# A change to a kernel

A Trainium2 kernel in raw Bass. Each change is traced through the code before it is run; then its result is given, and at the end why.

## The inputs

From the reference program:

~~~python
kernel_name = 'mk_prb_d1_jaxref_r4_4993da'
_drawn_inputs = setup_inputs
def setup_inputs(seed: int=0):
    np.random.seed(seed)
    _w = jnp.asarray
    def _L0_attn_setup():
        import jax, jax.numpy as jnp
        import numpy as np
        EMBED_DIM = 256
        NUM_HEADS = 16
        HEAD_DIM = EMBED_DIM // NUM_HEADS
        LN_EPS = 1e-05
        def _layernorm(x, g, b):
            mu = jnp.mean(x, axis=-1, keepdims=True)
            var = jnp.mean(jnp.square(x - mu), axis=-1, keepdims=True)
            return (x - mu) * jax.lax.rsqrt(var + LN_EPS) * g + b
        key = jax.random.key(seed)
        ks = jax.random.split(key, 5)
        N, L, C = (32, 577, EMBED_DIM)
        x = jax.random.normal(ks[0], (N, L, C), dtype=jnp.float32)
        ln1_g = jnp.ones((C,), dtype=jnp.float32)
        ln1_b = jnp.zeros((C,), dtype=jnp.float32)
        w_in = jax.random.normal(ks[1], (3 * C, C), dtype=jnp.float32) * C ** (-0.5)
        b_in = jax.random.normal(ks[2], (3 * C,), dtype=jnp.float32) * 0.02
        w_out = jax.random.normal(ks[3], (C, C), dtype=jnp.float32) * C ** (-0.5)
        b_out = jax.random.normal(ks[4], (C,), dtype=jnp.float32) * 0.02
        return {'x': x, 'ln1_g': ln1_g, 'ln1_b': ln1_b, 'w_in': w_in, 'b_in': b_in, 'w_out': w_out, 'b_out': b_out}
    _L0_attn_in = _L0_attn_setup()
    def _L0_ffn_setup():
        import jax, jax.numpy as jnp
        import numpy as np
        EMB = 256
        FF = 4 * EMB
        def _ternary(w):
            scale = jnp.maximum(jnp.mean(jnp.abs(w)), 1e-08)
            w_t = jnp.clip(jnp.round(w / scale), -1.0, 1.0)
            return w + jax.lax.stop_gradient(w_t - w)
        key = jax.random.key(seed)
        kx, k1, k2, kb1, kb2 = jax.random.split(key, 5)
        x = jax.random.normal(kx, (4, 512, EMB), dtype=jnp.float32)
        lim1 = 1.0 / np.sqrt(EMB)
        lim2 = 1.0 / np.sqrt(FF)
        W1 = jax.random.uniform(k1, (FF, EMB), jnp.float32, -lim1, lim1)
        b1 = jax.random.uniform(kb1, (FF,), jnp.float32, -lim1, lim1)
        W2 = jax.random.uniform(k2, (EMB, FF), jnp.float32, -lim2, lim2)
        b2 = jax.random.uniform(kb2, (EMB,), jnp.float32, -lim2, lim2)
        return {'x': x, 'W1': W1, 'b1': b1, 'W2': W2, 'b2': b2}
    _L0_ffn_in = _L0_ffn_setup()
    _d = {'L0_attn_x': _L0_attn_in['x'], 'L0_attn_ln1_g': _L0_attn_in['ln1_g'], 'L0_attn_ln1_b': _L0_attn_in['ln1_b'], 'L0_attn_w_in': _L0_attn_in['w_in'], 'L0_attn_b_in': _L0_attn_in['b_in'], 'L0_attn_w_out': _L0_attn_in['w_out'], 'L0_attn_b_out': _L0_attn_in['b_out'], 'L0_ffn_W1': _L0_ffn_in['W1'], 'L0_ffn_b1': _L0_ffn_in['b1'], 'L0_ffn_W2': _L0_ffn_in['W2'], 'L0_ffn_b2': _L0_ffn_in['b2']}
    _x0 = _d['L0_attn_x']
    _d['L0_attn_x'] = jax.random.normal(jax.random.fold_in(jax.random.key(seed), 1), (2, 2048, 256), dtype=_x0.dtype)
    del _x0
    return _d
def setup_inputs(seed=0):
    import zlib
    import numpy as np
    out = dict(_drawn_inputs(seed))
    spreads = {'L0_attn_ln1_g': (1.0, 0.6), 'L0_attn_ln1_b': (0.0, 0.8)}
    factors = {'L0_attn_w_in': 8.0,
     'L0_attn_b_in': 8.0,
     'L0_attn_w_out': 8.0,
     'L0_attn_b_out': 64.0,
     'L0_ffn_b1': 25.32,
     'L0_ffn_b2': 64.0}
    for name, (base, spread) in spreads.items():
        noise = np.random.default_rng([zlib.crc32(name.encode()), seed]).standard_normal(out[name].shape)
        drawn = base * np.exp(spread * noise) if base else spread * noise
        out[name] = jnp.asarray(drawn.astype(out[name].dtype))
    for name, factor in factors.items():
        out[name] = (out[name] * factor).astype(out[name].dtype)
    return out
~~~

## The kernel

This version passes the check below. Parts that the changes do not touch are left out, as marked.

~~~python
from contextlib import ExitStack
import concourse.bass as bass
from concourse import mybir
F32 = mybir.dt.float32
BF16 = mybir.dt.bfloat16
ALU = mybir.AluOpType
ACT = mybir.ActivationFunctionType
AX = mybir.AxisListType
ds = bass.ds
P = 128
EPS = 1e-5
BANK = 512
KEY_PARTS = (0, 1, 2, 0, 1, 0)
QRY_PARTS = (0, 0, 0, 1, 1, 2)
AHEAD = 2
ROT = 3
def wait(eng, sem, value):
    if not isinstance(value, int) or value > 0:
        eng.wait_ge(sem, value)
def attention_ffn(nc, x, ln_g, ln_b, wq_t, wv_t, wo_t, bq, bv, bo, w1_t, b1, w2_t, b2, ident, out):
    NB, L, C = x.shape
    FF = w1_t.shape[1]
    D = 16
    H = C // D
    NH = NB * H
    KC = C // P
    KF = FF // P
    NBLK = L // P
    NCH = L // BANK
    TG = BANK // P
    NT = NB * L // P
    NG = NT // TG
    GB = NG // NB
    HC = P // D
    NHALF = 2 * NBLK
    NE = NBLK * NCH
    SPLIT = len(KEY_PARTS) * D
    KROWS = SPLIT + 2
    W = 2 * BANK
    SCALE = 1.0 / float(D) ** 0.5
    assert NCH == 4 and NB == 2 and NH > 2 * ROT
    x_v = x.rearrange("b (g t p) c -> (b g) p t c", t=TG, p=P)
    out_v = out.rearrange("b (g t p) c -> (b g) p t c", t=TG, p=P)
    q_dram = nc.dram_tensor("q_parts", (3, C, NB * L), BF16, kind="Internal").ap()
    o_dram = nc.dram_tensor("o_heads", (NH, NCH, 2 * D, BANK), F32, kind="Internal").ap()
    r_dram = nc.dram_tensor("o_recip", (NH, NCH, BANK), F32, kind="Internal").ap()
    ctx = ExitStack()
    with ctx:
        def sb(name, shape, dt=F32):
            return ctx.enter_context(nc.sbuf_tensor(name, shape, dt))
        def sem(name):
            return ctx.enter_context(nc.semaphore(name))
# ... lines 53 to 59 stand in the diff
        bq_col = sb("bq_col", [P, KC]); b1_col = sb("b1_col", [P, KF])
        bv_row = sb("bv_row", [P, C]); bo_row = sb("bo_row", [P, C]); b2_row = sb("b2_row", [P, C])
        bias_row = sb("bias_row", [P, C])
        wabs = sb("wabs", [P, 2]); thr = sb("thr", [P, 2]); half = sb("half", [P, 2]); nhalf = sb("nhalf", [P, 2])
        expo = sb("minus_half", [P, TG])
        xin = sb("xin", [P, TG, C]); xn = sb("xn", [P, TG, C]); zn = sb("zn", [P, TG, C])
        stats = sb("stats", [P, TG, 6]); mv = sb("mean_var", [P, TG, 2])
        carrier = sb("wait_carrier", [P, 1])
        eps = sb("eps", [P, TG])
        veps = sb("var_eps", [P, TG]); rstd = sb("rstd", [P, TG])
        x1 = sb("x1", [P, KC, BANK], BF16); x2 = sb("x2", [P, KC, BANK], BF16); x3 = sb("x3", [P, KC, BANK], BF16)
        xr = sb("x_rest", [P, KC, BANK])
        zt = sb("zt", [P, KC, BANK])
# ... lines 73 to 79 stand in the diff
        key = [sb(f"key{i}", [P, L], BF16) for i in range(ROT)]
        qry = [sb(f"qry{i}", [P, L], BF16) for i in range(ROT)]
        vst = sb("v_ones", [P, NBLK, 2 * D])
        prob = [w1, w2]
        part_max = sb("part_max", [P, NBLK, 2]); neg_max = sb("neg_max", [P, NBLK])
        max_split = sb("max_split", [P, 2, NBLK], BF16)
        max_rows = sb("max_rows", [2 * NBLK, P], BF16)
        o_sb = xin[:, 0:2, :].rearrange("p t c -> p (t c)")
        sums, rsum = ([z[0:H * NCH, 2 * b:2 * b + 2, :].rearrange("p t c -> p (t c)") for b in range(NB)]
                      for z in (xn, zn))
        ot = [hid[:, KC * i:KC * (i + 1), :] for i in range(2)]
        rb = [hid[:, KC * (i + 2):KC * (i + 3), :] for i in range(2)]
        on = [xr, qf]
        y = [z[:, :, :].rearrange("p k (t c) -> p (k t) c", c=C) for z in (zt, qr)]
        ps = ctx.enter_context(nc.psum_tensor("ps", [P, 8 * BANK], F32))
        def bank(b, n=1):
            return ps[:, b * BANK:(b + n) * BANK]
        tr_x = [bank(0), bank(1)]
        tr_z = [bank(2), bank(3)]
        pq = [bank(4), bank(5)]
# ... lines 100 to 115 stand in the diff
        s_b = sem("pass_b"); s_e = sem("exp_done"); s_vs = sem("v_staged"); s_pv = sem("pv_done")
        s_o = sem("o_evacuated"); s_os = sem("o_stored")
# ... lines 118 to 125 stand in the diff
            blk, half_ = a // 2, a % 2
            for j in range(2):
                col = half_ * W + j * BANK
                mm = eng.matmul(pa[n][:, j * BANK:(j + 1) * BANK], key[v][0:SPLIT, blk * P:(blk + 1) * P],
                                qry[v][0:SPLIT, col:col + BANK], start=True, stop=True)
            mm.then_inc(s_a, 1)
        def max_transpose(eng, h):
            eng.wait_ge(s_m, 3 * h + 3)
            wait(eng, s_mc, h)
            eng.transpose(pm[0:2 * NBLK, 0:P], max_split[:, :, :].rearrange("p s k -> p (s k)"), idb[:, :]).then_inc(s_mt, 1)
        def pv_block(eng, h, kb):
            eng.wait_ge(s_e, NE * h + NCH * (kb + 1))
            if kb % (NBLK // 2) == 0:
                eng.wait_ge(s_vs, 2 * h + 1 + kb // (NBLK // 2))
            if kb == 0:
                wait(eng, s_o, h)
            for c in range(NCH):
                mm = eng.matmul(pv[32 * c:32 * c + 2 * D, :], vst[:, kb, :],
# ... lines 144 to 168 stand in the diff
                    if blk == 0:
                        eng.wait_ge(s_ld[(k + ahead) % ROT], 96 * (j + (k + ahead) // ROT + 1))
                    a_half(eng, h + ahead, (k + ahead) % ROT, 2 * blk)
                    a_half(eng, h + ahead, (k + ahead) % ROT, 2 * blk + 1)
                if kb == NBLK - AHEAD and left >= 1:
                    max_transpose(eng, h + 1)
            if left == 0:
                pv_block(eng, h, NBLK - 1)
# ... lines 177 to 202 stand in the diff
                sp.dma_start(key[v][0:3 * D, :], src).then_inc(s_ld[v], 16)
                sp.dma_start(key[v][3 * D:5 * D, :], src[0:2]).then_inc(s_ld[v], 16)
                sp.dma_start(key[v][5 * D:6 * D, :], src[0]).then_inc(s_ld[v], 16)
                at = 0
                for part, times in ((0, 3), (1, 2), (2, 1)):
                    one = src[part:part + 1].to_broadcast((times, D, L)) if times > 1 else src[part]
                    sp.dma_start(qry[v][at * D:(at + times) * D, :], one).then_inc(s_ld[v], 16)
                    at += times
            def max_rows_in(h, v):
                sp.wait_ge(s_mc, h + 1)
                sp.dma_start(qry[v][SPLIT:KROWS, :].rearrange("s (k p) -> s k p", p=P), max_rows[:, :]).then_inc(s_mr, 16)
# ... lines 214 to 222 stand in the diff
            def sp_head(h, i):
                sp.wait_ge(s_b, NE * h)
                load_head(h + 2, (i + 2) % ROT)
                store_o(h - 1)
                max_rows_in(h + 1, (i + 1) % ROT)
            n_it = (NH - 3) // ROT
            with sp.Fori(0, n_it) as j:
                for u in range(ROT):
                    sp_head(j * ROT + (u + 1), u + 1)
            for h in range(1 + n_it * ROT, NH):
                if h + 2 < NH:
                    sp_head(h, h)
                else:
                    store_o(h - 1)
                    if h + 1 < NH:
                        max_rows_in(h + 1, (h + 1) % ROT)
            def spread_recip(b):
                sp.dma_start(sums[b], o_dram[b * H:(b + 1) * H, :, D, :].rearrange("h c n -> (h c) n")).then_inc(s_sl, 16)
# ... lines 241 to 248 stand in the diff
                        h0 = b * H + k * HC
                        sp.dma_start(ot[c % 2][:, k, :], o_dram[ds(h0, HC), c, 0:D, :]).then_inc(s_ol[c % 2], 16)
                        sp.dma_start(rb[c % 2][:, k, :],
# ... lines 252 to 273 stand in the diff
                    pool.wait_ge(s_rs, 4 * g + 2 * n + 1)
                    pool.tensor_tensor(rstd[:, :], veps[:, :], expo[:, :], ALU.pow).then_inc(s_rs, 1)
                for t in range(TG):
# ... lines 277 to 292 stand in the diff
                pool.tensor_copy(vst[:, k0:k0 + NBLK // 2, 0:D],
                                 v_all[:, ds(b * NBLK + k0, NBLK // 2), ds(hh * D, D)]).then_inc(s_vs, 1)
# ... lines 295 to 300 stand in the diff
                    pool.wait_ge(s_pv, NBLK * h - NBLK // 2 * (1 - n))
                    stage(h, n)
# ... lines 303 to 331 stand in the diff
                    last = dve.bn_stats(stats[:, t, :], src[:, t, :])
                last.then_inc(s_ln, 1)
                dve.wait_ge(s_ln, base + 1)
                dve.memset(carrier[:, :], 0.0)
                for t in range(TG):
                    last = dve.bn_aggr(mv[:, t, :], stats[:, t, :])
                last.then_inc(s_ln, 1)
                dve.wait_ge(s_ln, base + 2)
                dve.wait_ge(s_rs, 4 * g + 2 * n + 2)
                for t in range(TG):
                    last = dve.tensor_scalar(dst[:, t, :], src[:, t, :], mv[:, t, 0:1], rstd[:, t:t + 1],
# ... lines 343 to 370 stand in the diff
                for k in range(KC):
                    dve.wait_ge(s_q2, KC * g + k + 1)
                    dve.tensor_tensor(qp[:, k, 2, :], qr[:, k, :], qp[:, k, 1, :], ALU.subtract).then_inc(s_q3, 1)
                for t in range(TG):
# ... lines 375 to 387 stand in the diff
                dve.wait_ge(s_m, 3 * h + 1)
# ... lines 389 to 397 stand in the diff
            def add_resid(g, i, stored):
                wait(dve, s_out[i], 16 * stored)
                for t in range(0, TG, 2):
                    dve.wait_ge(s_y, 2 * g + t // 2 + 1)
                    dve.tensor_tensor(y[i][:, t:t + 2, :], py[t // 2].rearrange("p (t c) -> p t c", t=2),
                                      resid[:, ds(g * TG + t, 2), :], ALU.add).then_inc(s_yd, 1)
            def normalise(b, first):
                for c in range(NCH):
                    g = b * NCH + c
                    if first and c == 2:
                        recip(1)
                    dve.wait_ge(s_ol[c % 2], 32 * KC * (b * NCH // 2 + c // 2 + 1))
                    wait(dve, s_y, 2 * (g - 1))
                    for k in range(KC):
                        dve.tensor_tensor(on[c % 2][:, k, :], ot[c % 2][:, k, :], rb[c % 2][:, k, :],
                                          ALU.mult).then_inc(s_on, 1)
                    if c > 0 or not first:
                        add_resid(g - 1, (c - 1) % 2, b * (NCH // 2) + (c - 1) // 2)
            recip(0)
            normalise(0, True)
            with dve.Fori(1, NB) as b:
                normalise(b, False)
# ... lines 420 to 430 stand in the diff
                    act.wait_ge(s_xr, KC * g + k + 1)
                    act.activation(x2[:, k, :], xr[:, k, :], ACT.Copy).then_inc(s_x2, 1)
                if not first:
                    ffn_out(g - 1)
                    act.wait_ge(s_q3, KC * g)
                    act.wait_ge(s_qs, 16 * KC * g)
                for k in range(KC):
                    act.wait_ge(s_q, KC * g + k + 1)
                    act.activation(qf[:, k, :], pq[k], ACT.Identity, bias=bq_col[:, k:k + 1]).then_inc(s_qa, 1)
                    act.activation(qp[:, k, 0, :], pq[k], ACT.Identity, bias=bq_col[:, k:k + 1]).then_inc(s_qa, 1)
# ... lines 441 to 455 stand in the diff
                group(g, False)
            ffn_out(NG - 1)
            def evacuate(h):
                act.wait_ge(s_pv, NBLK * (h + 1))
                wait(act, s_os, 16 * h)
                act.activation(o_sb, pv, ACT.Copy).then_inc(s_o, 1)
            def copy_max(h):
                act.wait_ge(s_mt, h + 1)
                wait(act, s_mr, 16 * h)
                act.activation(max_rows[:, :], pm[0:2 * NBLK, 0:P], ACT.Copy).then_inc(s_mc, 1)
            def head(h, first=False, last=False):
                for kb in range(NBLK):
                    for c in range(NCH):
# ... lines 469 to 475 stand in the diff
                    if kb == NBLK - AHEAD and not last:
                        copy_max(h + 1)
            copy_max(0)
            head(0, first=True)
            with act.Fori(1, NH - 1) as h:
                head(h)
            head(NH - 1, last=True)
            evacuate(NH - 1)
            with act.Fori(0, NB) as b:
                for c in range(NCH):
                    g = b * NCH + c
                    act.wait_ge(s_yd, 2 * (g + 1))
# ... lines 488 to 538 stand in the diff
                        mm = pe.matmul(pq[t // 2][:, (t % 2) * C:(t % 2 + 1) * C], zt[:, k, t * P:(t + 1) * P],
                                       wv[:, k, :], start=(k == 0), stop=(k == KC - 1))
# ... lines 541 to 562 stand in the diff
                for k in range(1, ROT + 1):
# ... lines 564 to 569 stand in the diff
                    pe.wait_ge(s_on, KC * (g + 1))
                    for t in range(TG):
                        if t % 2 == 0:
                            wait(pe, s_yd, 2 * g + t // 2 - 1)
                        for k in range(KC):
                            mm = pe.matmul(py[t // 2][:, (t % 2) * C:(t % 2 + 1) * C], on[c % 2][:, k, t * P:(t + 1) * P],
                                           wo[:, k, :], start=(k == 0), stop=(k == KC - 1))
                        if t % 2:
                            mm.then_inc(s_y, 1)
            project(0)
            with pe.Fori(1, NB) as b:
                project(b)
def kernel(L0_attn_x, L0_attn_ln1_g, L0_attn_ln1_b, L0_attn_w_in, L0_attn_b_in, L0_attn_w_out, L0_attn_b_out,
           L0_ffn_W1, L0_ffn_b1, L0_ffn_W2, L0_ffn_b2):
    import numpy as np
    import concourse.bacc as bacc
# ... lines 586 to 592 left out
    arrays = {
        "x": array(L0_attn_x),
        "ln_g": columns(L0_attn_ln1_g), "ln_b": columns(L0_attn_ln1_b),
        "wq_t": array(w_in[0:c].T), "wv_t": array(w_in[2 * c:3 * c].T), "wo_t": array(np.asarray(L0_attn_w_out).T),
        "bq": columns(b_in[0:c]), "bv": array(b_in[None, 2 * c:3 * c]), "bo": array(np.asarray(L0_attn_b_out)[None, :]),
        "w1_t": array(np.asarray(L0_ffn_W1).T), "b1": columns(L0_ffn_b1),
        "w2_t": array(np.asarray(L0_ffn_W2).T), "b2": array(np.asarray(L0_ffn_b2)[None, :]),
        "ident": np.eye(P, dtype=np.float32),
# ... lines 601 to 607 left out
    return r.results[0]["out"]
~~~

## The check

Each version is built for the chip and then run in the instruction-level simulator with its race detector on. The run must end, and the outputs must be finite and agree with the reference within bounds. A version can fail by a data race, a semaphore race, a deadlock, NaN or inf, wrong values, a read of memory that it has not written, or a refusal by the build. The simulator fills memory that was never written with NaN and refuses most reads of bytes that still belong to an earlier tile.

## Change 1, to the kernel above

~~~diff
--- before.py
+++ after.py
@@ -53,7 +53,7 @@
         wq = sb("wq", [P, KC, C]); wv = sb("wv", [P, KC, C]); wo = sb("wo", [P, KC, C])
         w1 = sb("w1", [P, KC * FF]); w2 = sb("w2", [P, KF * C])
         w1t = sb("w1_ternary", [P, KC, FF], BF16)
-        w2t = sb("w2_ternary", [P, KF, C])
+        w2t = sb("w2_ternary", [P, KF, C], BF16)
         idf = sb("ident_f32", [P, P]); idb = sb("ident_bf16", [P, P], BF16)
         ones = sb("ones", [P, P])
         g_col = sb("g_col", [P, KC]); b_col = sb("b_col", [P, KC])
@@ -73,7 +73,10 @@
         qf = sb("qf", [P, KC, BANK]); qr = sb("q_rest", [P, KC, BANK])
         qp = sb("q_split", [P, KC, 3, BANK], BF16)
         hid = sb("hidden", [P, KF, BANK])
-        below = hid[:, 0:KC * FF // BANK, :].rearrange("p f n -> p (f n)")
+        hid3 = sb("hidden3", [P, KF, BANK], BF16)
+        hp = [w1[:, :].bitcast(BF16).rearrange("p (f n) -> p f n", f=KF),
+              w2[:, :].bitcast(BF16).rearrange("p (f n) -> p f n", f=KF), hid3]
+        below = hid3[:, :, :].rearrange("p f n -> p (f n)").bitcast(F32)
         f2 = sb("ffn_out", [P, TG, C])
         resid = sb("resid", [P, NT, C])
         v_all = sb("v_all", [P, NT, C])
@@ -100,16 +103,21 @@
         pf = [bank(6), bank(7)]
         pa = [bank(0, 2), bank(2, 2)]
         pb = [bank(4), bank(5)]
+        pb_last = [bank(4), bank(5), bank(0), bank(1)]
         pv = bank(6)
         pm = bank(7)[:, 0:P // 2].bitcast(BF16)
         py = [bank(0), bank(1)]
-        s_w = sem("weights_loaded"); s_c = sem("constants"); s_x = sem("x_loaded")
-        s_wd = sem("weight_dve"); s_wp = sem("weight_pe")
+        s_id = sem("ident_loaded"); s_col = sem("columns_loaded"); s_row = sem("rows_loaded")
+        s_wq = sem("wq_loaded"); s_wv = sem("wv_loaded"); s_wo = sem("wo_loaded")
+        s_w = [sem("w1_loaded"), sem("w2_loaded")]
+        s_c = sem("ones_done"); s_pc = sem("pool_constants"); s_x = sem("x_loaded"); s_idb = sem("ident_bf16_done")
+        s_wa = sem("weight_abs_sums"); s_wp = sem("weight_scales"); s_wd = sem("weight_dve")
         s_ln = sem("ln_dve"); s_rs = sem("ln_pool"); s_xb = sem("x_plus_bias")
         s_tr = sem("transposed"); s_x1 = sem("x1"); s_xr = sem("x_rest_done"); s_x2 = sem("x2"); s_x3 = sem("x3")
         s_z = sem("zt_done"); s_q = sem("q_psum"); s_qa = sem("q_biased"); s_qr = sem("q_rest_done")
         s_q2 = sem("q2"); s_q3 = sem("q3"); s_qs = sem("q_stored"); s_v = sem("v_psum"); s_vd = sem("v_done")
-        s_h = sem("hidden_psum"); s_g = sem("gelu_done"); s_f = sem("ffn_psum"); s_fe = sem("ffn_evacuated")
+        s_h = sem("hidden_psum"); s_g = sem("gelu_done"); s_hr = sem("hidden_rest"); s_h2 = sem("hidden2"); s_h3 = sem("hidden3_done");
+        s_f = sem("ffn_psum"); s_fe = sem("ffn_evacuated")
         s_ra = sem("resid_done")
         s_ld = [sem(f"head_loaded{i}") for i in range(ROT)]; s_a = sem("pass_a"); s_r = sem("row_max"); s_m = sem("max_dve")
         s_mt = sem("max_transposed"); s_mc = sem("max_copied"); s_mr = sem("max_rows_in_place")
@@ -118,8 +126,6 @@
         s_sl = sem("sums_loaded"); s_rc = sem("recip_done"); s_rw = sem("recip_stored")
         s_ol = [sem(f"o_loaded{i}") for i in range(2)]; s_on = sem("o_normalised"); s_y = sem("y_psum"); s_yd = sem("y_done")
         s_out = [sem(f"out_stored{i}") for i in range(2)]
-        N_W = 13
-        N_CONST = ROT + 6
         def a_half(eng, h, v, a):
             n = a % 2
             wait(eng, s_r, NHALF * h + a - 1)
@@ -144,25 +150,31 @@
                                 prob[kb % 2][:, c * BANK:(c + 1) * BANK],
                                 start=(kb == 0), stop=(kb == NBLK - 1))
             mm.then_inc(s_pv, 1)
-        def b_chunk(eng, h, v, kb, c):
+        def b_chunk(eng, h, v, kb, c, ring):
             i = NCH * kb + c
             if i == 0:
                 eng.wait_ge(s_mr, 16 * (h + 1))
-            wait(eng, s_e, NE * h + i - 1)
-            eng.matmul(pb[i % 2], key[v][0:KROWS, kb * P:(kb + 1) * P],
+            if ring is pb or i < 2:
+                wait(eng, s_e, NE * h + i - 1)
+            elif i >= len(ring):
+                wait(eng, s_e, NE * h + i + 1 - len(ring))
+            eng.matmul(ring[i % len(ring)], key[v][0:KROWS, kb * P:(kb + 1) * P],
                        qry[v][0:KROWS, c * BANK:(c + 1) * BANK], start=True, stop=True).then_inc(s_b, 1)
         def pe_head(eng, j, k):
             h = j * ROT + k
             first, left = isinstance(h, int) and h == 0, NH - 1 - h if isinstance(h, int) else ROT
+            ring = pb if left else pb_last
+            if not left:
+                eng.wait_ge(s_r, NHALF * NH)
             for kb in range(NBLK):
-                b_chunk(eng, h, k % ROT, kb, 0)
-                b_chunk(eng, h, k % ROT, kb, 1)
+                b_chunk(eng, h, k % ROT, kb, 0, ring)
+                b_chunk(eng, h, k % ROT, kb, 1, ring)
                 if kb > 0:
                     pv_block(eng, h, kb - 1)
                 elif not first:
                     pv_block(eng, h - 1, NBLK - 1)
-                b_chunk(eng, h, k % ROT, kb, 2)
-                b_chunk(eng, h, k % ROT, kb, 3)
+                b_chunk(eng, h, k % ROT, kb, 2, ring)
+                b_chunk(eng, h, k % ROT, kb, 3, ring)
                 ahead = 1 + (kb + AHEAD) // NBLK
                 if left >= ahead:
                     blk = (kb + AHEAD) % NBLK
@@ -177,26 +189,19 @@
         block = ctx.enter_context(nc.Block())
         @block.sync
         def _(sp):
-            for dst, src in ((wq, wq_t), (wv, wv_t), (wo, wo_t)):
-                sp.dma_start(dst[:, :, :], src.rearrange("(k p) n -> p k n", p=P)).then_inc(s_w, 16)
-            sp.dma_start(w1[:, :].rearrange("p (k n) -> p k n", k=KC), w1_t.rearrange("(k p) n -> p k n", p=P)).then_inc(s_w, 16)
-            sp.dma_start(w2[:, :].rearrange("p (k n) -> p k n", k=KF), w2_t.rearrange("(k p) n -> p k n", p=P)).then_inc(s_w, 16)
-            for dst, src in ((idf, ident), (g_col, ln_g), (b_col, ln_b), (bq_col, bq), (b1_col, b1)):
-                sp.dma_start(dst[:, :], src).then_inc(s_w, 16)
-            for dst, src in ((bv_row, bv), (bo_row, bo), (b2_row, b2)):
-                sp.dma_start(dst[:, :], src.to_broadcast((P, C))).then_inc(s_w, 16)
+            sp.dma_start(xin[:, :, :], x_v[0]).then_inc(s_x, 16)
+            for dst, src, s in ((wq, wq_t, s_wq), (wv, wv_t, s_wv), (wo, wo_t, s_wo)):
+                sp.dma_start(dst[:, :, :], src.rearrange("(k p) n -> p k n", p=P)).then_inc(s, 16)
             def store_q(g):
                 sp.wait_ge(s_q3, KC * (g + 1))
                 for k in range(KC):
                     sp.dma_start(q_dram[:, k * P:(k + 1) * P, ds(g * BANK, BANK)].rearrange("s p n -> p s n"),
                                  qp[:, k, :, :]).then_inc(s_qs, 16)
-            sp.dma_start(xin[:, :, :], x_v[0]).then_inc(s_x, 16)
             with sp.Fori(1, NG) as g:
                 sp.wait_ge(s_ln, 6 * g)
                 sp.wait_ge(s_xb, g)
                 sp.dma_start(xin[:, :, :], x_v[ds(g, 1)].rearrange("o p t c -> (o p) t c")).then_inc(s_x, 16)
                 store_q(g - 1)
-            store_q(NG - 1)
             def load_head(h, v):
                 b, hh = h // H, h % H
                 src = q_dram[:, ds(hh * D, D), ds(b * L, L)]
@@ -214,9 +219,10 @@
             def store_o(h):
                 sp.wait_ge(s_o, h + 1)
                 sp.dma_start(o_dram[ds(h, 1)].rearrange("h c r n -> (h c r) n"), o_sb).then_inc(s_os, 16)
-            sp.wait_ge(s_qs, 16 * KC * NG)
             load_head(0, 0)
             load_head(1, 1)
+            store_q(NG - 1)
+            sp.wait_ge(s_qs, 16 * KC * NG)
             max_rows_in(0, 0)
             load_head(2, 2)
             max_rows_in(1, 1)
@@ -241,8 +247,8 @@
                 sp.wait_ge(s_rc, b + 1)
                 sp.dma_start(r_dram[b * H:(b + 1) * H].rearrange("h c n -> (h c) n"), rsum[b]).then_inc(s_rw, 16)
                 sp.wait_ge(s_rw, 16 * (b + 1))
-            def load_o(b, chunks):
-                for c in chunks:
+            def load_o(b):
+                for c in range(NCH):
                     g = b * NCH + c
                     wait(sp, s_on, KC * (g - 1))
                     for k in range(KC):
@@ -252,22 +258,23 @@
                                      r_dram[ds(h0, HC), c:c + 1, :].to_broadcast((HC, D, BANK))).then_inc(s_ol[c % 2], 16)
             sp.wait_ge(s_os, 16 * (NH - 1))
             spread_recip(0)
-            load_o(0, range(0, 2))
+            load_o(0)
             store_o(NH - 1)
             sp.wait_ge(s_os, 16 * NH)
             spread_recip(1)
-            load_o(0, range(2, NCH))
-            load_o(1, range(NCH))
+            load_o(1)
             for i in range(2):
                 sp.wait_ge(s_out[i], 16 * NG // 2)
         @block.gpsimd
         def _(pool):
-            pool.memset(expo[:, :], -0.5).then_inc(s_c, 1)
-            pool.memset(eps[:, :], EPS).then_inc(s_c, 1)
-            pool.wait_ge(s_w, 16 * N_W)
-            pool.tensor_tensor(bias_row[:, :], bo_row[:, :], b2_row[:, :], ALU.add).then_inc(s_c, 1)
-            pool.wait_ge(s_c, N_CONST)
-            def group(g, first):
+            sets = [(expo[:, :], -0.5), (eps[:, :], EPS), (vst[:, :, :], 1.0)] + [(k[SPLIT:P, :], 1.0) for k in key]
+            for n, (dst, value) in enumerate(sets):
+                pool.memset(dst, value).then_inc(s_pc, 1)
+                pool.wait_ge(s_pc, n + 1)
+            pool.wait_ge(s_row, 48)
+            pool.tensor_tensor(bias_row[:, :], bo_row[:, :], b2_row[:, :], ALU.add).then_inc(s_row, 1)
+            pool.wait_ge(s_row, 49)
+            def group(g, add=True):
                 for n in range(2):
                     pool.wait_ge(s_ln, 6 * g + 3 * n + 2)
                     pool.tensor_tensor(veps[:, :], mv[:, :, 1], eps[:, :], ALU.add).then_inc(s_rs, 1)
@@ -277,16 +284,17 @@
                     last = pool.tensor_tensor(resid[:, ds(g * TG + t, 1), :].rearrange("p o c -> p (o c)"),
                                               xin[:, t, :], bias_row[:, :], ALU.add)
                 last.then_inc(s_xb, 1)
-                if not first:
-                    add_ffn(g - 1)
+                if add:
+                    add_ffn(g - 2)
             def add_ffn(g):
                 pool.wait_ge(s_fe, 2 * (g + 1))
                 pool.wait_ge(s_xb, g + 1)
                 pool.tensor_tensor(resid[:, ds(g * TG, TG), :], resid[:, ds(g * TG, TG), :], f2[:, :, :],
                                    ALU.add).then_inc(s_ra, 1)
-            group(0, True)
-            with pool.Fori(1, NG) as g:
-                group(g, False)
+            group(0, add=False)
+            group(1, add=False)
+            with pool.Fori(2, NG) as g:
+                group(g)
             def stage(h, n):
                 b, hh = h // H, h % H
                 k0 = n * NBLK // 2
@@ -295,6 +303,7 @@
             pool.wait_ge(s_vd, TG * NG)
             stage(0, 0)
             stage(0, 1)
+            add_ffn(NG - 2)
             add_ffn(NG - 1)
             with pool.Fori(1, NH) as h:
                 for n in range(2):
@@ -303,29 +312,20 @@
         @block.vector
         def _(dve):
             dve.memset(ones[:, :], 1.0).then_inc(s_c, 1)
-            dve.memset(vst[:, :, :], 1.0).then_inc(s_c, 1)
-            for i in range(ROT):
-                dve.memset(key[i][SPLIT:P, :], 1.0).then_inc(s_c, 1)
-            dve.wait_ge(s_w, 16 * N_W)
-            dve.tensor_copy(idb[:, :], idf[:, :]).then_inc(s_c, 1)
-            dve.tensor_reduce(wabs[:, 0:1], w1[:, :], AX.X, ALU.add, apply_absolute_value=True)
-            dve.tensor_reduce(wabs[:, 1:2], w2[:, :], AX.X, ALU.add, apply_absolute_value=True).then_inc(s_wd, 1)
-            dve.wait_ge(s_wp, 1)
-            dve.tensor_scalar(thr[:, :], bank(7)[:, 0:2], 1.0 / (FF * C), 1e-8, ALU.mult, ALU.max).then_inc(s_wd, 1)
-            dve.wait_ge(s_wd, 2)
-            dve.tensor_scalar(half[:, :], thr[:, :], 0.5, None, ALU.mult)
-            dve.tensor_scalar(nhalf[:, :], thr[:, :], -0.5, None, ALU.mult).then_inc(s_wd, 1)
-            dve.wait_ge(s_wd, 3)
-            n = 3
-            for j, (src, dst) in enumerate(((w1, w1t), (w2, w2t))):
+            def ternary(j, src, dst):
+                n = 4 * j
+                dve.wait_ge(s_wp, j + 1)
+                dve.tensor_scalar(thr[:, j:j + 1], pf[j][:, 0:1], 1.0 / (FF * C), 1e-8,
+                                  ALU.mult, ALU.max).then_inc(s_wd, 1)
+                dve.wait_ge(s_wd, n + 1)
+                dve.tensor_scalar(half[:, j:j + 1], thr[:, j:j + 1], 0.5, None, ALU.mult)
+                dve.tensor_scalar(nhalf[:, j:j + 1], thr[:, j:j + 1], -0.5, None, ALU.mult).then_inc(s_wd, 1)
+                dve.wait_ge(s_wd, n + 2)
                 dve.tensor_scalar(below, src[:, :], nhalf[:, j:j + 1], None, ALU.is_lt).then_inc(s_wd, 1)
-                n += 1
-                dve.wait_ge(s_wd, n)
+                dve.wait_ge(s_wd, n + 3)
                 dve.scalar_tensor_tensor(out=dst[:, :, :].rearrange("p k n -> p (k n)"), in0=src[:, :],
                                          scalar=half[:, j:j + 1], in1=below, op0=ALU.is_gt,
                                          op1=ALU.subtract).then_inc(s_wd, 1)
-                n += 1
-                dve.wait_ge(s_wd, n)
             def norm(g, n, src, dst):
                 base = 6 * g + 3 * n
                 for t in range(TG):
@@ -343,28 +343,26 @@
                                              ALU.subtract, ALU.mult)
                 last.then_inc(s_ln, 1)
                 dve.wait_ge(s_ln, base + 3)
-            def group(g, first):
+            def norms(g):
                 dve.wait_ge(s_x, 16 * (g + 1))
-                if not first:
-                    dve.wait_ge(s_tr, g)
+                wait(dve, s_tr, g)
                 norm(g, 0, xin, xn)
                 norm(g, 1, xn, zn)
+            def operands(g):
                 dve.wait_ge(s_tr, g + 1)
-                if not first:
-                    dve.wait_ge(s_x2, KC * g)
+                wait(dve, s_x2, KC * g)
                 for k in range(KC):
                     dve.wait_ge(s_x1, KC * g + k + 1)
                     dve.tensor_tensor(xr[:, k, :], tr_x[k], x1[:, k, :], ALU.subtract).then_inc(s_xr, 1)
-                if not first:
-                    dve.wait_ge(s_v, 2 * g)
+                wait(dve, s_v, 2 * g)
                 for k in range(KC):
                     dve.tensor_scalar(zt[:, k, :], tr_z[k], g_col[:, k:k + 1], b_col[:, k:k + 1],
                                       ALU.mult, ALU.add).then_inc(s_z, 1)
                 for k in range(KC):
                     dve.wait_ge(s_x2, KC * g + k + 1)
                     dve.tensor_tensor(x3[:, k, :], xr[:, k, :], x2[:, k, :], ALU.subtract).then_inc(s_x3, 1)
-                if not first:
-                    dve.wait_ge(s_qs, 16 * KC * g)
+            def results(g, rows=None):
+                wait(dve, s_qs, 16 * KC * g)
                 for k in range(KC):
                     dve.wait_ge(s_qa, 2 * (KC * g + k + 1))
                     dve.tensor_tensor(qr[:, k, :], qf[:, k, :], qp[:, k, 0, :], ALU.subtract).then_inc(s_qr, 1)
@@ -375,13 +373,25 @@
                     dve.wait_ge(s_v, 2 * g + t // 2 + 1)
                     dve.tensor_tensor(v_all[:, ds(g * TG + t, 1), :].rearrange("p o c -> p (o c)"),
                                       pq[t // 2][:, (t % 2) * C:(t % 2 + 1) * C], bv_row[:, :], ALU.add).then_inc(s_vd, 1)
-            group(0, True)
-            with dve.Fori(1, NG) as g:
-                group(g, False)
-            def row_max(h):
-                for a in range(NHALF):
-                    dve.wait_ge(s_a, NHALF * h + a + 1)
-                    dve.tensor_reduce(part_max[:, a // 2, a % 2:a % 2 + 1], pa[a % 2], AX.X, ALU.max).then_inc(s_r, 1)
+                def rest(i):
+                    dve.wait_ge(s_g, 2 * (KF * g + 2 * i + 2))
+                    dve.tensor_tensor(hid[:, 2 * i:2 * i + 2, :], hid[:, 2 * i:2 * i + 2, :],
+                                      hp[0][:, 2 * i:2 * i + 2, :], ALU.subtract).then_inc(s_hr, 1)
+                def third(i):
+                    dve.wait_ge(s_h2, KF // 2 * g + i + 1)
+                    dve.tensor_tensor(hp[2][:, 2 * i:2 * i + 2, :], hid[:, 2 * i:2 * i + 2, :],
+                                      hp[1][:, 2 * i:2 * i + 2, :], ALU.subtract).then_inc(s_h3, 1)
+                rest(0)
+                for i in range(1, KF // 2):
+                    if rows:
+                        rows(4)
+                    rest(i)
+                    third(i - 1)
+                third(KF // 2 - 1)
+            def half_max(h, a):
+                dve.wait_ge(s_a, NHALF * h + a + 1)
+                dve.tensor_reduce(part_max[:, a // 2, a % 2:a % 2 + 1], pa[a % 2], AX.X, ALU.max).then_inc(s_r, 1)
+            def split_max(h):
                 dve.wait_ge(s_r, NHALF * (h + 1))
                 dve.tensor_reduce(neg_max[:, :], part_max[:, :, :], AX.X, ALU.max, negate=True).then_inc(s_m, 1)
                 wait(dve, s_mt, h)
@@ -389,9 +399,32 @@
                 dve.tensor_copy(max_split[:, 0, :], neg_max[:, :]).then_inc(s_m, 1)
                 dve.wait_ge(s_m, 3 * h + 2)
                 dve.tensor_tensor(max_split[:, 1, :], neg_max[:, :], max_split[:, 0, :], ALU.subtract).then_inc(s_m, 1)
-            row_max(0)
+            dve.wait_ge(s_id, 16)
+            dve.tensor_copy(idb[:, :], idf[:, :]).then_inc(s_idb, 1)
+            norms(0)
+            dve.wait_ge(s_col, 64)
+            operands(0)
+            ternary(0, w1, w1t)
+            ternary(1, w2, w2t)
+            norms(1)
+            dve.wait_ge(s_row, 49)
+            results(0)
+            with dve.Fori(1, NG - 1) as g:
+                operands(g)
+                norms(g + 1)
+                results(g)
+            operands(NG - 1)
+            halves = iter(range(NHALF))
+            def first_rows(n):
+                for _ in range(n):
+                    half_max(0, next(halves))
+            results(NG - 1, first_rows)
+            first_rows(NHALF - 4 * (KF // 2 - 1))
+            split_max(0)
             with dve.Fori(1, NH) as h:
-                row_max(h)
+                for a in range(NHALF):
+                    half_max(h, a)
+                split_max(h)
             def recip(b):
                 dve.wait_ge(s_sl, 16 * (b + 1))
                 dve.reciprocal(rsum[b], sums[b]).then_inc(s_rc, 1)
@@ -420,11 +453,23 @@
             add_resid(NG - 1, (NG - 1) % 2, (NG - 1) // 2)
         @block.scalar
         def _(act):
-            act.wait_ge(s_w, 16 * N_W)
+            act.dma_start(idf[:, :], ident).then_inc(s_id, 16)
+            act.dma_start(w1[:, :].rearrange("p (k n) -> p k n", k=KC), w1_t.rearrange("(k p) n -> p k n", p=P)).then_inc(s_w[0], 16)
+            for dst, src in ((g_col, ln_g), (b_col, ln_b), (bq_col, bq), (b1_col, b1)):
+                act.dma_start(dst[:, :], src).then_inc(s_col, 16)
+            act.dma_start(w2[:, :].rearrange("p (k n) -> p k n", k=KF), w2_t.rearrange("(k p) n -> p k n", p=P)).then_inc(s_w[1], 16)
+            for dst, src in ((bv_row, bv), (bo_row, bo), (b2_row, b2)):
+                act.dma_start(dst[:, :], src.to_broadcast((P, C))).then_inc(s_row, 16)
+            def abs_sum(j, w):
+                act.wait_ge(s_w[j], 16)
+                act.activation(hid[:, KF // 2 * j:KF // 2 * (j + 1), :].rearrange("p f n -> p (f n)"), w[:, :], ACT.Abs,
+                               accum_out=wabs[:, j:j + 1]).then_inc(s_wa, 1)
+            abs_sum(0, w1)
+            abs_sum(1, w2)
+            act.wait_ge(s_col, 64)
             def group(g, first):
                 act.wait_ge(s_tr, g + 1)
-                if not first:
-                    act.wait_ge(s_h, KF * g)
+                wait(act, s_h, KF * g)
                 for k in range(KC):
                     act.activation(x1[:, k, :], tr_x[k], ACT.Copy).then_inc(s_x1, 1)
                 for k in range(KC):
@@ -441,15 +486,25 @@
                 for k in range(KC):
                     act.wait_ge(s_qr, KC * g + k + 1)
                     act.activation(qp[:, k, 1, :], qr[:, k, :], ACT.Copy).then_inc(s_q2, 1)
+                wait(act, s_h3, KF // 2 * g)
                 for f in range(KF):
                     act.wait_ge(s_h, KF * g + f + 1)
                     act.activation(hid[:, f, :], pf[f % 2], ACT.Gelu, bias=b1_col[:, f:f + 1]).then_inc(s_g, 1)
+                    if first and f == 0:
+                        act.wait_ge(s_wd, 8)
+                    act.activation(hp[0][:, f, :], pf[f % 2], ACT.Gelu, bias=b1_col[:, f:f + 1]).then_inc(s_g, 1)
+                    if f % 2 and f > 1:
+                        second(g, f // 2 - 1)
+                second(g, KF // 2 - 1)
+            def second(g, i):
+                act.wait_ge(s_hr, KF // 2 * g + i + 1)
+                act.activation(hp[1][:, 2 * i:2 * i + 2, :], hid[:, 2 * i:2 * i + 2, :], ACT.Copy).then_inc(s_h2, 1)
             def ffn_out(g):
                 for j in range(2):
                     act.wait_ge(s_f, 2 * g + j + 1)
                     if j == 0:
                         wait(act, s_ra, g)
-                    act.activation(f2[:, 2 * j:2 * j + 2, :].rearrange("p t c -> p (t c)"), pq[j],
+                    act.activation(f2[:, 2 * j:2 * j + 2, :].rearrange("p t c -> p (t c)"), pf[j],
                                    ACT.Copy).then_inc(s_fe, 1)
             group(0, True)
             with act.Fori(1, NG) as g:
@@ -469,7 +524,8 @@
                         act.wait_ge(s_b, NE * h + NCH * kb + c + 1)
                         if c == 0 and not (first and kb < 2):
                             act.wait_ge(s_pv, NBLK * h + kb - 1)
-                        act.activation(prob[kb % 2][:, c * BANK:(c + 1) * BANK], pb[c % 2], ACT.Exp,
+                        ring = pb_last if last else pb
+                        act.activation(prob[kb % 2][:, c * BANK:(c + 1) * BANK], ring[c % len(ring)], ACT.Exp,
                                        scale=SCALE).then_inc(s_e, 1)
                         if kb == 0 and c == 1 and not first:
                             evacuate(h - 1)
@@ -488,51 +544,59 @@
                     act.dma_start(out_v[ds(g, 1)].rearrange("o p t c -> (o p) t c"), y[c % 2]).then_inc(s_out[c % 2], 16)
         @block.tensor
         def _(pe):
-            pe.wait_ge(s_w, 16 * N_W)
-            pe.wait_ge(s_c, N_CONST)
-            pe.wait_ge(s_wd, 1)
-            pe.matmul(bank(7)[:, 0:2], ones[:, :], wabs[:, :], start=True, stop=True).then_inc(s_wp, 1)
-            pe.wait_ge(s_wd, 7)
-            def ffn_down(g, t):
-                if t == 0:
-                    pe.wait_ge(s_g, KF * (g + 1))
-                    pe.wait_ge(s_vd, TG * (g + 1))
+            def ffn_down(g, t, between=None):
                 for f in range(KF):
-                    mm = pe.matmul(pq[t // 2][:, (t % 2) * C:(t % 2 + 1) * C], hid[:, f, t * P:(t + 1) * P],
-                                   w2t[:, f, :], start=(f == 0), stop=(f == KF - 1))
-                if t % 2:
-                    mm.then_inc(s_f, 1)
-            def group(g, first):
+                    for i in range(3):
+                        mm = pe.matmul(pf[t // 2][:, (t % 2) * C:(t % 2 + 1) * C], hp[i][:, f, t * P:(t + 1) * P],
+                                       w2t[:, f, :], start=(f == 0 and i == 0), stop=(f == KF - 1 and i == 2))
+                    if f == KF - 1 and t % 2:
+                        mm.then_inc(s_f, 1)
+                    if between and f % 2:
+                        between()
+            def group(g, between=None):
                 pe.wait_ge(s_ln, 6 * g + 6)
-                if not first:
-                    pe.wait_ge(s_z, KC * g)
-                    pe.wait_ge(s_xr, KC * g)
+                wait(pe, s_z, KC * g)
+                wait(pe, s_xr, KC * g)
                 for src, dst in ((xn, tr_x), (zn, tr_z)):
                     for k in range(KC):
                         for t in range(TG):
                             mm = pe.transpose(dst[k][:, t * P:(t + 1) * P], src[:, t, k * P:(k + 1) * P], idf[:, :])
                 mm.then_inc(s_tr, 1)
+                first = isinstance(g, int) and g == 0
                 if not first:
+                    pe.wait_ge(s_h3, KF // 2 * g)
                     for t in range(TG):
                         ffn_down(g - 1, t)
-                    pe.wait_ge(s_fe, 2 * g)
+                wait(pe, s_vd, TG * g)
                 for o in range(KC):
                     for k in range(KC):
                         if o == 0:
                             pe.wait_ge(s_z, KC * g + k + 1)
                         mm = pe.matmul(pq[o], wq[:, k, o * P:(o + 1) * P], zt[:, k, :], start=(k == 0), stop=(k == KC - 1))
                     mm.then_inc(s_q, 1)
-                def hidden(f):
-                    if f >= 2 or not first:
-                        pe.wait_ge(s_g, KF * g + f - 1)
+                if first:
+                    for j in range(2):
+                        pe.wait_ge(s_wa, j + 1)
+                        pe.matmul(pf[j][:, 0:1], ones[:, :], wabs[:, j:j + 1], start=True, stop=True).then_inc(s_wp, 1)
+                    pe.wait_ge(s_wd, 5)
+                def hidden(f, between=None):
+                    if f < 2:
+                        wait(pe, s_fe, 2 * (g - 1) + f + 1)
+                    else:
+                        pe.wait_ge(s_g, 2 * (KF * g + f - 1))
                     for k in range(KC):
                         for i, part in enumerate((x1, x2, x3)):
                             mm = pe.matmul(pf[f % 2], w1t[:, k, f * P:(f + 1) * P], part[:, k, :],
                                            start=(k == 0 and i == 0), stop=(k == KC - 1 and i == 2))
-                    mm.then_inc(s_h, 1)
+                        if k == KC - 1:
+                            mm.then_inc(s_h, 1)
+                        if between:
+                            between()
                 pe.wait_ge(s_x3, KC * (g + 1))
                 hidden(0)
                 hidden(1)
+                if first:
+                    pe.wait_ge(s_wv, 16)
                 pe.wait_ge(s_qa, 2 * KC * (g + 1))
                 for t in range(TG):
                     for k in range(KC):
@@ -541,22 +605,34 @@
                     if t % 2:
                         mm.then_inc(s_v, 1)
                 for f in range(2, KF):
-                    hidden(f)
-            group(0, True)
-            with pe.Fori(1, NG) as g:
-                group(g, False)
-            pe.wait_ge(s_z, KC * NG)
-            pe.wait_ge(s_xr, KC * NG)
+                    hidden(f, between)
+            pe.wait_ge(s_id, 16)
+            pe.wait_ge(s_c, 1)
+            pe.wait_ge(s_pc, 3 + ROT)
+            pe.wait_ge(s_wq, 16)
+            group(0)
+            with pe.Fori(1, NG - 1) as g:
+                group(g)
+            halves = iter([(0, a) for a in range(NHALF)] + [(1, a) for a in range(2 * AHEAD)])
+            def first_a():
+                h, a = next(halves, (None, None))
+                if h is None:
+                    return
+                if (h, a) == (0, 0):
+                    pe.wait_ge(s_z, KC * NG)
+                    pe.wait_ge(s_xr, KC * NG)
+                if a == 0:
+                    pe.wait_ge(s_ld[h], 96)
+                a_half(pe, h, h, a)
+            group(NG - 1, first_a)
+            pe.wait_ge(s_h3, KF // 2 * NG)
             for t in range(TG):
-                ffn_down(NG - 1, t)
-            pe.wait_ge(s_ld[0], 96)
-            for a in range(NHALF):
-                a_half(pe, 0, 0, a)
+                ffn_down(NG - 1, t, first_a)
+            for _ in range(NHALF):
+                first_a()
+            pe.wait_ge(s_idb, 1)
+            pe.wait_ge(s_fe, 2 * NG)
             max_transpose(pe, 0)
-            pe.wait_ge(s_fe, 2 * NG)
-            pe.wait_ge(s_ld[1], 96)
-            for a in range(2 * AHEAD):
-                a_half(pe, 1, 1, a)
             pe_head(pe, 0, 0)
             n_it = (NH - 3) // ROT
             with pe.Fori(0, n_it) as j:
@@ -564,6 +640,7 @@
                     pe_head(pe, j, k)
             for h in range(1 + n_it * ROT, NH):
                 pe_head(pe, 0, h)
+            pe.wait_ge(s_wo, 16)
             def project(b):
                 for c in range(NCH):
                     g = b * NCH + c
~~~

### Trace

1. Hunks in order.
- `w2t` becomes BF16. `hid3` is new; `hp` views `w1`, `w2`, `hid3` as bf16; `below` moves from `hid` to `hid3`.
- `pb_last` gives the last head banks 4, 5, 0, 1. Load semaphores are split; `s_pc`, `s_wa`, `s_hr`, `s_h2`, `s_h3` are new.
- `b_chunk` and `pe_head` take a ring.
- SP: x goes first; `load_head(0)`, `load_head(1)` precede `store_q(NG - 1)`; `load_o(0)` is done whole.
- Pool: takes over memsets; `add_ffn` lags two groups.
- DVE: `ternary`, split group, `rest`/`third`, first head's row maxima inside group 7.
- ACT: issues loads, `abs_sum`, second Gelu, `second`; `ffn_out` reads `pf`.
- PE: three-part `ffn_down` into `pf`, scale matmuls inside group 0, `first_a`.

2. Sizes. KC=2, KF=8, NG=8, NH=32, NBLK=16, NHALF=32, NE=64. `w1` is 2048 fp32 = 8192 B, so 4096 bf16 = KF*BANK; `w2` likewise. `hid3` is 8192 B, viewed as 2048 fp32 for `below`, matching `src`. Growth is 8192-4096 = 4096 B. The listed tensors total about 198,700 B against about 208 KiB usable (by the Trainium skill's SBUF page). It fits by over 5 KiB.

3. Loads. ACT issues four column DMAs (64) and three row DMAs (48). DVE waits `s_col` 64 before `operands(0)`, ACT before Gelu. Pool waits 48 on `s_row`, adds, and increments to 49; DVE waits 49 before `bv_row`. Can 49 be met early? Pool's increment exists only after all 48, so no. `idf`: PE and DVE wait `s_id` 16. `wq`, `wv` and `wo` are each waited on before use. DVE does not wait on `w1`, but `s_wp` follows PE's `s_wa` wait, which follows ACT's `s_w[j]` wait.

4. Constants. `sets` has 3+3 entries, and PE waits `s_pc` 6. Memsets cover key partitions 96-127; the loads write 0-95. `stage` overwrites parts of `vst` on Pool after its own `s_pc` wait, so the Q7-core caveat does not bite.

5. Scales. ACT writes |w| into halves of `hid` (4*512 = 2048 each) with sums to `wabs`. PE writes `pf[0]`, then `pf[1]`, column 0; DVE reads each after `s_wp` j+1. PE waits `s_wd` 5 before `hidden(0)`: the fifth increment is `thr[:, 1:2]`, so both banks are read, and the fourth finished `w1t`. VectorE is strict FIFO by the Trainium skill, and every step of `ternary` also waits. `below` is rewritten after wait 6, past the reader at 4. ACT overwrites `w1` through `hp[0]` only after `s_wd` 8, when both ternaries are done.
Cycle? DVE needs `s_wp`, PE needs `s_z` from `operands(0)`, issued earlier. None.

6. Hidden split, group g. Each f gives two `s_g`; `hidden(f)` waits 2*(8g+f-1), both Gelus of f-2. ACT at f=3 calls `second(g,0)`, waiting on `s_hr`, given by `rest(0)` after `s_g` for f=1. `rest(1)` needs f=3, issued before `second(0)`; `third(0)` follows. At f=5, `second(1)` needs `rest(1)`, which precedes `third(0)`. The end drains through `second(3)` and `third(3)`.
Reuse: ACT's wait `s_h3` 4g frees `hid`; `ffn_out(g-1)` has waited `s_f` 2g, so `hp` parts are no longer read. DVE writes `hp[2]` after `s_h2` of g, also past that. `hp` and `w2t` are both bf16, so the matmul operands agree; the three parts rebuild the fp32 value closely.

7. `pf` sharing. `ffn_down(g-1)` overwrites banks 6-7 after `s_h3` 4g, which implies all Gelu reads. `hidden(0)` and `hidden(1)` of g wait `s_fe` 2g-1 and 2g. At g=0 the values -1 and 0 are skipped by `wait`. Each column half finishes before the other half's `start`, so cleared bits destroy no sum. `pq` is rewritten after `s_vd` 4g.

8. DVE order `operands(g)`, `norms(g+1)`, `results(g)`. `norms(g+1)` waits `s_tr` g+1 before overwriting `xn`. Its x load is SP trip g+1, after `store_q(g-1)`, satisfied by `results(g-1)`. Its rstd is Pool `group(g+1)`, after `add_ffn(g-2)` needing `s_fe` 2g-2, from ACT group g-1. No cycle. At g=6 it makes norm 7, the last.
ACT's `ffn_out(6)` needs `s_ra` 6: Pool groups 2..7 did `add_ffn(0..5)`. `ffn_out(7)` needs 7: `add_ffn(6)` follows the `s_vd` 32 wait, which group 7 provides earlier.

9. Early `load_head(0)`: are q groups 0-3 landed in DRAM? SP has only issued them. SP's last trip waits `s_q3` 14; DVE reached that in `results(6)` after `wait(dve, s_qs, 16 * KC * g)` = 192, the complete count for groups 0-5. Heads 0 and 1 read batch 0, groups 0-3. The transitive chain closes it, using full DMA counts as the Trainium skill's DMA page requires. `load_head(2)` follows the 256 wait.

10. Group 7 interleaving. `hidden(2..7)` call `first_a` 12 times, placing a0..a11. `a_half` waits `s_r` a-1.
- First: a0 and a1 after `hidden(2)`; a2 and a3 in `hidden(3)` wait 1 and 2. DVE's first `rows(4)` needs only a0..a3, after `rest(0)`, whose f=1 Gelu needs no maximum.
- Middle: a4..a7 sit in `hidden(4)`, `hidden(5)`; those need Gelu f=2 and f=3. ACT's `second(0)` needs `rest(0)`, already done.
- Last: a8..a11, then `rest(3)` needs f=7, whose `s_h` is before a11.
PE then waits `s_h3` 32, which needs no a12. `ffn_down` makes 16 calls (a12..a27), DVE takes the remaining 20 rows, and the final loop issues a28..a31 and four of head 1. Head 1's a2 waits `s_r` 33, supplied by DVE's next loop without a transpose. Banks 0-3 are first overwritten after `s_z` 16 and `s_xr` 16. Accumulations in banks 6-7 are not disturbed by these.

11. `max_transpose(pe, 0)` uses bank 7 after `s_fe` 16, and `idb` after `s_idb`. Bank 4 in `b_chunk` follows `s_mr`, which descends from `split_max(0)`, later on DVE than all `v_all` reads. Exp overwrites `w1`/`w2` after ACT's `s_f` 16.

12. Last head. PE waits `s_r` 1024 before banks 0-1. Chunk 0 waits `s_e` 64h-1, chunk 1 waits 64h; chunks 2 and 3 are fresh; chunk 4 waits 64h+1, so chunk 0 was read. ACT's `ring[c]` equals i%4. Before `py` reuses banks 0-1, PE's final `pv_block` waits for all exponentials.

13. `load_o(0)` before `store_o(31)`. c=2 waits `s_on` 2, c=3 waits 4. DVE gives 4 at c=1, ahead of `recip(1)` at c=2, so SP can reach `spread_recip(1)`. DVE's `add_resid(0)` waits for PE, which ends head 31 from ACT's `evacuate(30)`; `evacuate(31)` needs `s_os` 496, already awaited by SP. No cycle.

14. Weighing. The riskiest new access is the early DRAM read in `load_head(0)`, closed by `wait(dve, s_qs, 16 * KC * g)` ahead of `s_q3`. The `rows` interleaving also drains. The remaining doubts are `accum_out` semantics, on which the Trainium skill says only that fp32 results are summed, and the mixed increments on `s_row`. The forecast is a pass.

Verdict before the run: it passes the check (chance of passing: 84 in 100).

### Result

The version passed the check.

## Why change 1 passed

A near version failed with a data race:

~~~text
PsumBankConflict: PSUM bank conflict (core 0): DVE READ(ps) and the earlier PE WRITE(ps) both use PSUM bank 7, partitions 0-31, and nothing orders them: the earlier instruction is PE instruction #22 and engine DVE is only synchronized with PE instructions through #21.
Prior Instruction I-2051 :  PE Matmult wait:S[weight_abs_sums]>=2 out=[dt.float32@ps_set+3585:[[4096, 128], [1, 1]]] in=[dt.float32@wabs_set+1:[[2, 128], [1, 1]], dt.float32@ones_set:[[128, 128], [1, 128]]] start_tensor_calc=True stop_tensor_calc=True tile_size=(128, 128) tile_position=(0, 0)  update:S[weight_scales]++1
[cut]
~~~

From that version to this one (the hunks that bear on the fault; 3 others are left out):

~~~diff
--- before.py
+++ after.py
@@ -316,5 +316,5 @@
                 n = 4 * j
                 dve.wait_ge(s_wp, j + 1)
-                dve.tensor_scalar(thr[:, j:j + 1], pf[1][:, j:j + 1], 1.0 / (FF * C), 1e-8,
+                dve.tensor_scalar(thr[:, j:j + 1], pf[j][:, 0:1], 1.0 / (FF * C), 1e-8,
                                   ALU.mult, ALU.max).then_inc(s_wd, 1)
                 dve.wait_ge(s_wd, n + 1)
@@ -569,5 +578,5 @@
                     for j in range(2):
                         pe.wait_ge(s_wa, j + 1)
-                        pe.matmul(pf[1][:, j:j + 1], ones[:, :], wabs[:, j:j + 1], start=True, stop=True).then_inc(s_wp, 1)
+                        pe.matmul(pf[j][:, 0:1], ones[:, :], wabs[:, j:j + 1], start=True, stop=True).then_inc(s_wp, 1)
                     pe.wait_ge(s_wd, 5)
                 def hidden(f, between=None):
~~~

The easiest place to break is the pair of scale matmuls in PE's first group. PE issues them back to back, gated only by `s_wa`, while DVE reads the first sum after `s_wp` reaches 1. The second matmul may then still be writing.

`pe.matmul(pf[j][:, 0:1], ...)` and the read `pf[j][:, 0:1]` put the sums in banks 6 and 7. The unordered write and read therefore touch different banks, and the second read waits for `s_wp` 2. `pe.wait_ge(s_wd, 5)` then keeps `hidden(0)` and `hidden(1)` off both banks until both `thr` reads are done.

The near version used column `j` of `pf[1]` for both. Its message names PE instruction #22, which waits `S[weight_abs_sums]>=2` and writes offset 3585 = 7*512+1, column 1 of bank 7. DVE was synchronized only through #21, so the DVE read is likely the first `thr` read, of column 0. The columns are disjoint, but the bank is shared.

The deciding rule is in the message and in the Trainium skill's PSUM page: two engines may not access one bank and quadrant unordered, whatever the columns. The near diff's three other hunks are not printed; the two shown are those given as bearing on the fault.

On a chip. No chip run of this version is shown, and a pass in the simulator leaves that open.

The trace in hindsight. The forecast was right. Step 5 holds the deciding lines ("PE writes `pf[0]`, then `pf[1]`"). It never says that DVE's first read may overlap PE's second write and is safe only because the banks differ; step 14 ranked the DRAM read as riskiest instead.

Step 5, "every step of `ternary` also waits", is false: four of its five DVE operations follow a wait, and `nhalf` follows `half` with none, needing only `thr`.

Step 11, "all `v_all` reads", is false: DVE writes `v_all` there and reads `pq`.

Step 10, "a0 and a1 after `hidden(2)`", is false for a0: `between()` is called after each `k`, so a0 and its waits stand inside `hidden(2)`, before its last matmuls and its `s_h` increment. Those waits need nothing from that increment, so nothing deadlocks.

The pass settles, in the simulator, step 14's doubts about `accum_out` and the mixed `s_row` increments. No step rested on left-out lines.

To carry over. When several small matmul results are consumed one at a time by another engine, check that a result being read does not share a PSUM bank and quadrant with a later matmul not yet waited for; disjoint columns do not help.
